# A change to a kernel

A Trainium2 kernel in raw Bass. Each change is traced through the code before it is run; then its result is given, and at the end why.

## The inputs

The reference program's inputs, by name, type and shape:

~~~text
L0_attn_x: float32 [4, 2048, 256]
L0_attn_Wq_down: float32 [256, 1024]
L0_attn_Wk_down: float32 [256, 1024]
L0_attn_Wv_down: float32 [256, 1024]
L0_attn_Wq_up_c: float32 [64, 8]
L0_attn_Wq_up_e: float32 [64, 8]
L0_attn_Wk_up_c: float32 [64, 8]
L0_attn_Wk_up_e: float32 [64, 8]
L0_attn_Wv_up: float32 [64, 16]
L0_attn_Wc: float32 [256, 256]
L0_ffn_W_fc: float32 [1024, 256]
L0_ffn_ln_w: float32 [1024]
L0_ffn_ln_b: float32 [1024]
L0_ffn_W_proj: float32 [256, 1024]
~~~

## The kernel

This version passes the check below. Parts that the changes do not touch are left out, as marked.

~~~python
import concourse.bass as bass
from concourse import mybir
from contextlib import ExitStack
fp32 = mybir.dt.float32
fp16 = mybir.dt.float16
bf16 = mybir.dt.bfloat16
ALU = mybir.AluOpType
ACT = mybir.ActivationFunctionType
AX = mybir.AxisListType
P = 128
B, T, C = 4, 2048, 256
H, L, DH = 16, 64, 16
HID = 1024
CC = C // P
HC = HID // P
CH = 512
# ... lines 17 to 31 left out
class Steps:
# ... lines 33 to 36 left out
    def done(self, instruction):
        self.n += 1
        instruction.then_inc(self.sem, 1)
    def wait(self):
        self.eng.wait_ge(self.sem, self.base + self.n)
# ... lines 42 to 49 left out
def make_weights(nc, io, w):
    with ExitStack() as ctx:
        def sb(name, shape, dt=fp32):
            return ctx.enter_context(nc.sbuf_tensor(name, shape, dt))
        def ps(name, shape, dt=fp32):
            return ctx.enter_context(nc.psum_tensor(name, shape, dt))
        def sem(name):
            return ctx.enter_context(nc.semaphore(name))
        down = [sb(f"w_down{m}", [P, CC, H * L]) for m in range(3)]
        downT = sb("w_downT", [P, H // 2, C])
        up = [sb(f"w_up{m}", [P, 16]) for m in range(3)]
        upd = [sb(f"w_upd{m}", [P, 2, DH]) for m in range(3)]
        foldT = sb("w_foldT", [P, 2, C])
        fc = sb("w_fc_raw", [P, HC, C])
        pj = sb("w_proj_raw", [P, CC, HID])
        pabs = sb("w_proj_abs", [P, CC, HID], fp16)
        fneg = sb("w_fneg", [P, HC, C], fp16)
        fter = sb("w_fter", [P, HC, C], fp16)
        pneg = sb("w_pneg", [P, CC, HID], fp16)
        pter = sb("w_pter", [P, CC, HID], fp16)
        ln = sb("w_ln", [P, 2, HC])
        lnn = sb("w_ln_normal", [P, 2, HC])
        lns = sb("w_ln_split", [P, 2, HC, 2], fp16)
        csum = sb("w_column_parts", [2, 2, C])
        lmax = sb("w_ln_max", [P, 2])
        lall = sb("w_ln_all", [P, 2])
# ... lines 76 to 81 left out
        ones = sb("w_ones", [P, P])
# ... lines 83 to 85 left out
        prec = sb("w_prec", [P, 3])
        qkrec = sb("w_qkrec", [P, 1])
        wqk = sb("w_qk_raw", [P, CC, 4 * P])
        wv = sb("w_v_raw", [P, CC, C])
        idh = sb("w_idh", [P, P], fp16)
        xn = sb("w_xn", [P, SUB, C])
# ... lines 92 to 97 left out
        tp = [ps(f"wp_t{i}", [P, CH]) for i in range(2)]
        fo = ps("wp_fo", [P, CH])
        fq = ps("wp_fq", [P, CH])
        th = [ps(f"wp_h{i}", [P, 1024], fp16) for i in range(2)]
        sm = ps("wp_s", [P, CH])
        xp = ps("wp_x", [P, CH])
# ... lines 104 to 111 left out
        s_dve = sem("w_dve_steps")
# ... lines 113 to 115 left out
        s_sum = sem("w_sum_ready")
        s_ter = sem("w_ternary_ready")
# ... lines 118 to 124 left out
        s_thr = sem("w_ternary_transposed_read")
        s_lmax = sem("w_ln_max_rows")
        s_lrow = sem("w_ln_max_row")
        s_ldiag = sem("w_ln_max_diag")
        s_lall = sem("w_ln_max_all")
        s_split = sem("w_ln_split_ready")
        s_cs = sem("w_column_sums")
        s_csr = sem("w_column_sums_read")
        s_cb = sem("w_column_sums_all")
# ... lines 134 to 144 left out
        s_xl = sem("w_xl_ready")
        block = ctx.enter_context(nc.Block())
        ups = [("Wq_up_c", "Wq_up_e"), ("Wk_up_c", "Wk_up_e"), ("Wv_up",)]
        UPD = (4, 8, 10)
        @block.sync
        def _(sp):
            x_v = io["x"].rearrange("(n s p) c -> n p s c", p=P, s=SUB)
            def load_down(m, name):
                sp.dma_start(down[m][:, :, :], io[name].rearrange("(a p) n -> p a n", p=P)).then_inc(s_down[m], 16)
            sp.dma_start(fc[:, :, :], io["W_fc"].rearrange("(p a) c -> p a c", a=HC)).then_inc(s_fc, 16)
            load_down(0, "Wq_down")
            sp.dma_start(pj[:, :, :], io["W_proj"].rearrange("(a p) h -> p a h", p=P)).then_inc(s_pj, 16)
            load_down(1, "Wk_down")
            sp.dma_start(w["X"][0][:, :, :], x_v[0]).then_inc(w["x_loaded"][0], 16)
            load_down(2, "Wv_down")
            sp.dma_start(w["cos"][:, :], io["cos"]).then_inc(s_rope, 16)
            sp.dma_start(w["sin"][:, :], io["sin"]).then_inc(s_rope, 16)
            sp.dma_start(w["X"][1][:, :, :], x_v[1]).then_inc(w["x_loaded"][1], 16)
            sp.wait_ge(s_rope, 32)
        @block.gpsimd
        def _(pool):
            pool.memset(w["ident"][:, :], 0.0).then_inc(s_pool, 1)
            pool.memset(idh[:, :], 0.0).then_inc(s_pool, 1)
            pool.wait_ge(s_pool, 2)
            for m in (w["ident"], idh):
                pool.affine_select(out=m[:, :], in_=m[:, :], compare_op=ALU.not_equal, fill=1.0, base=0,
                                   pattern=[[-1, P]], channel_multiplier=1).then_inc(s_const, 1)
            pool.memset(ones[:, :], 1.0).then_inc(s_const, 1)
            pool.memset(w["mhalf"][:, :], -0.5).then_inc(s_const, 1)
            pool.memset(w["strip"][:, :, :, :], 0.0).then_inc(s_pool, 1)
            pool.wait_ge(s_pool, 3)
            for k in range(2):
                pool.memset(w["strip"][:, k, :, k:k + 1], 1.0).then_inc(s_const, 1)
            pool.wait_ge(s_const, 6)
            pool.tensor_tensor(out=rstd[:, :], in0=ones[:, 0:SUB], in1=w["mhalf"][:, :], op=ALU.pow).then_inc(s_pool, 1)
            pool.wait_ge(s_stats, 1)
            pool.wait_ge(s_pool, 4)
            pool.tensor_tensor(out=rstd[:, :], in0=ve[:, :], in1=w["mhalf"][:, :], op=ALU.pow).then_inc(s_rstd, 1)
            pool.wait_ge(s_qkrec, 1)
            pool.tensor_tensor(out=w["qscale"][:, :], in0=qkrec[:, :], in1=w["mhalf"][:, 0:1], op=ALU.pow).then_inc(s_qscale, 1)
        @block.vector
        def _(dve):
            me = Steps(dve, s_dve, 0)
            def spread_up(m):
                dve.wait_ge(s_up[m], 16 * 2 * len(ups[m]))
                for half in range(2):
                    r = slice(64 * half, 64 * half + 64)
                    if m == 2:
                        dve.tensor_copy(upd[m][r, half, :], up[m][r, :]).then_inc(s_upd, 1)
                        continue
                    eo = up[m][r, 8:16].rearrange("p (d g) -> p g d", g=2)
                    dve.tensor_copy(upd[m][r, half, 0:8], up[m][r, 0:8]).then_inc(s_upd, 1)
                    dve.tensor_copy(upd[m][r, half, 8:16].rearrange("p (g d) -> p g d", g=2), eo).then_inc(s_upd, 1)
            def threshold(n):
                dve.wait_ge(s_sum, n + 1)
                me.done(dve.tensor_scalar(thr[:, n:n + 1], sm[:, n:n + 1], 0.5 / (HID * C), 0.5 * W_EPS, ALU.mult, ALU.add))
                me.wait()
                me.done(dve.tensor_scalar(nthr[:, n:n + 1], thr[:, n:n + 1], -1.0, None, ALU.mult))
                me.wait()
            def ternary(n, raw, neg, ter):
                flat = [t[:, :, :].rearrange("p a b -> p (a b)") for t in (raw, neg, ter)]
                me.done(dve.tensor_scalar(flat[1], flat[0], nthr[:, n:n + 1], None, ALU.is_lt))
                me.wait()
                dve.scalar_tensor_tensor(out=flat[2], in0=flat[0], scalar=thr[:, n:n + 1], in1=flat[1],
                                         op0=ALU.is_gt, op1=ALU.subtract).then_inc(s_ter, 1)
            def max_diagonal(k, turned, row, diag, ready):
                me.done(dve.tensor_reduce(out=row[0:k, :], in_=turned, axis=AX.X, op=ALU.max))
                me.wait()
                dve.tensor_scalar(diag[0:k, 0:k], w["ident"][0:k, 0:k], row[0:k, 0:1], None, ALU.mult).then_inc(ready, 1)
            def low_x(cc):
                dve.wait_ge(s_xh, cc + 1)
                dve.tensor_tensor(out=xl[:, cc, :], in0=xp[:, :], in1=xh[:, cc, :], op=ALU.subtract).then_inc(s_xl, 1)
            for m in range(3):
                me.done(dve.memset(upd[m][:, :, :], 0.0))
            dve.wait_ge(s_const, 2)
            me.done(dve.tensor_reduce(out=w["mean_cols"][:, :], in_=w["ident"][:, :].rearrange("p (a k) -> p k a", k=2), axis=AX.X,
                                      op=ALU.add))
            me.wait()
            me.done(dve.tensor_scalar(w["mean_cols"][:, :], w["mean_cols"][:, :], 2.0 / (STRIP * HID), None, ALU.mult))
            me.wait()
# ... lines 225 to 233 stand in the diff
            spread_up(1)
            spread_up(2)
            dve.wait_ge(w["x_loaded"][0], 16)
            for s in range(SUB):
                i = dve.bn_stats(st6[:, s, :], w["X"][0][:, s, :])
            me.done(i)
            me.wait()
            for s in range(SUB):
                i = dve.bn_aggr(mv[:, s, :], st6[:, s, :])
            me.done(i)
            me.wait()
            dve.tensor_scalar(ve[:, :], mv[:, :, 1], LN_EPS, None, ALU.add).then_inc(s_stats, 1)
            threshold(1)
            ternary(1, pj, pneg, pter)
            dve.wait_ge(s_rstd, 1)
            me.done(dve.scalar_tensor_tensor(out=nmr[:, :], in0=mv[:, :, 0], scalar=-1.0, in1=rstd[:, :],
                                             op0=ALU.mult, op1=ALU.mult))
            me.wait()
            for s in range(SUB):
                i = dve.tensor_scalar(xn[:, s, :], w["X"][0][:, s, :], rstd[:, s:s + 1], nmr[:, s:s + 1], ALU.mult, ALU.add)
# ... lines 254 to 259 stand in the diff
            dve.tensor_copy(w["wmax"][:, :], lall[:, 0:1])
            me.done(dve.reciprocal(lrec[:, :], lall[:, :]))
            me.wait()
            for k in range(2):
                me.done(dve.tensor_scalar(lnn[:, k, :], ln[:, k, :], lrec[:, k:k + 1], None, ALU.mult))
            me.wait()
            dve.tensor_copy(w["lnw"][:, :], lnn[:, 0, :])
            me.done(dve.tensor_copy(lns[:, :, :, 0], lnn[:, :, :]))
            me.wait()
            dve.tensor_tensor(out=lns[:, :, :, 1], in0=lnn[:, :, :], in1=lns[:, :, :, 0], op=ALU.subtract).then_inc(s_split, 1)
            raws = [wqk[:, :, 0:2 * P], wqk[:, :, 2 * P:4 * P], wv[:, :, :]]
            highs = [w["WQKh"][:, :, 0:2 * P], w["WQKh"][:, :, 2 * P:4 * P], w["WVh"][:, :, :]]
            lows = [w["WQKl"][:, :, 0:2 * P], w["WQKl"][:, :, 2 * P:4 * P], w["WVl"][:, :, :]]
            def row_max(m):
                dve.wait_ge(s_fqr, m + 1)
                dve.tensor_reduce(out=pmax[:, m:m + 1], in_=raws[m], axis=AX.XY, op=ALU.max, apply_absolute_value=True)\
                    .then_inc(s_pmax, 1)
            def turned_max(i, m0, k):
                dve.wait_ge(s_prow, i + 1)
                max_diagonal(k, sm[0:k, (2 + i) * P:(3 + i) * P], prow[i], pdiag[i], s_pdiag)
            def reciprocals(i, m0, k):
                dve.wait_ge(s_pall, i + 1)
                me.done(dve.tensor_scalar(w["pall"][:, m0:m0 + k], sm[:, 4 + m0:4 + m0 + k], 1e-30, None, ALU.max))
# ... lines 283 to 312 stand in the diff
            def load_up(m):
                for half in range(2):
                    for k, name in enumerate(ups[m]):
                        wide = io[name].shape[1]
                        act.dma_start(up[m][64 * half:64 * half + 64, k * wide:(k + 1) * wide],
                                      io[name]).then_inc(s_up[m], 16)
            def turned_evac(m):
                for k in range(4):
                    act.wait_ge(s_tp, 4 * m + k + 1)
                    if m and k == 0:
                        act.wait_ge(s_fo, m)
                    act.activation(downT[:, 2 * k:2 * k + 2, :],
                                   tp[k % 2][:, :].rearrange("p (a c) -> p a c", a=2), ACT.Copy).then_inc(s_tpr, 1)
            def folded_evac(m):
                act.wait_ge(s_fo, m + 1)
                if m:
                    act.wait_ge(s_fq, m)
                act.activation(foldT[:, :, :], fo[:, :].rearrange("p (a c) -> p a c", a=2), ACT.Copy).then_inc(s_for, 1)
            def weights_evac(m):
                act.wait_ge(s_fq, m + 1)
                if m == 2:
                    act.activation(wv[:, :, :], fq[:, :].rearrange("p (a c) -> p a c", a=2), ACT.Copy).then_inc(s_fqr, 1)
                    return
                scale = float(DH) ** -0.5 if m == 0 else 1.0
                base = m * 2 * P
                for cc in range(CC):
                    src = fq[:, cc * C:(cc + 1) * C].rearrange("p (h e) -> p h e", e=DH)
                    act.activation(wqk[:, cc, base:base + P].rearrange("p (h e) -> p h e", e=8),
                                   src[:, :, 0:8], ACT.Copy, scale=scale)
                    for g in range(2):
                        i = act.activation(
                            wqk[:, cc, base + P + 64 * g:base + P + 64 * (g + 1)].rearrange("p (h d) -> p h d", d=4),
                            src[:, :, 8 + 4 * g:12 + 4 * g], ACT.Copy, scale=scale)
                i.then_inc(s_fqr, 1)
            def high_x(cc):
                act.wait_ge(s_xT, cc + 1)
                act.activation(xh[:, cc, :], xp[:, :], ACT.Copy).then_inc(s_xh, 1)
            load_up(0)
            act.dma_start(ln[:, 0, :], io["ln_w"].rearrange("(p a) -> p a", a=HC)).then_inc(s_ln, 16)
            act.dma_start(ln[:, 1, :], io["ln_b"].rearrange("(p a) -> p a", a=HC)).then_inc(s_ln, 16)
            load_up(1)
            load_up(2)
            turned_evac(0)
            act.wait_ge(s_pj, 16)
            act.activation(pabs[:, :, :], pj[:, :, :], ACT.Abs, accum_out=asum[:, 1:2]).then_inc(s_asump, 1)
            folded_evac(0)
            for n in range(2):
                act.wait_ge(s_th, n + 1)
# ... lines 361 to 368 stand in the diff
                act.activation(w["WP"][:, 4 * n:4 * n + 4, :], th[n][:, :].rearrange("p (a c) -> p a c", a=4), ACT.Copy)\
                    .then_inc(s_thr, 1)
            high_x(1)
            turned_evac(2)
            folded_evac(2)
            weights_evac(2)
        @block.tensor
        def _(pe):
            def total(n):
                pe.matmul(sm[:, n:n + 1], lhsT=ones[:, :], rhs=asum[:, n:n + 1], start=True, stop=True).then_inc(s_sum, 1)
            def turn_down(m):
                pe.wait_ge(s_down[m], 16)
                for k in range(4):
                    if 4 * m + k >= 2:
                        pe.wait_ge(s_tpr, 4 * m + k - 1)
                    for a in range(2):
                        for cc in range(CC):
                            i = pe.transpose(tp[k % 2][:, a * C + cc * P:a * C + (cc + 1) * P],
                                             down[m][:, cc, (2 * k + a) * P:(2 * k + a + 1) * P], w["ident"][:, :])
                    i.then_inc(s_tp, 1)
            def fold(m):
                pe.wait_ge(s_upd, UPD[m])
                if m:
                    pe.wait_ge(s_for, m)
                n = 2 * DH
                for hp in range(H // 2):
                    if hp % 2 == 0:
                        pe.wait_ge(s_tpr, 4 * m + hp // 2 + 1)
                    q = hp % 4
                    i = pe.matmul(fo[n * q:n * (q + 1), (hp // 4) * C:(hp // 4 + 1) * C], lhsT=upd[m][:, :, :].rearrange("p a n -> p (a n)"),
                                  rhs=downT[:, hp, :], start=True, stop=True, tile_position=(0, n * q))
                i.then_inc(s_fo, 1)
            def turn_back(m):
                pe.wait_ge(s_for, m + 1)
                if m:
                    pe.wait_ge(s_fqr, m)
                for cc in range(CC):
                    for j in range(2):
                        i = pe.transpose(fq[:, cc * C + j * P:cc * C + (j + 1) * P], foldT[:, j, cc * P:(cc + 1) * P], w["ident"][:, :])
                i.then_inc(s_fq, 1)
            def transpose_fc():
                pe.wait_ge(s_ter, 1)
                for cc in range(CC):
                    for hc in range(HC):
                        i = pe.transpose(th[cc][:, hc * P:(hc + 1) * P], fter[:, hc, cc * P:(cc + 1) * P], idh[:, :])
                    i.then_inc(s_th, 1)
            def transpose_proj():
                pv = pter[:, :, :].rearrange("p a (q k) -> p a k q", k=HC)
                pe.wait_ge(s_ter, 2)
                for n in range(2):
                    pe.wait_ge(s_thr, n + 1)
                    for k in range(4):
                        for oc in range(2):
                            i = pe.transpose(th[n][:, k * C + oc * P:k * C + (oc + 1) * P], pv[:, oc, 4 * n + k, :], idh[:, :])
                    i.then_inc(s_th, 1)
            def transpose_x(cc):
                pe.wait_ge(s_xn, 1)
                if cc:
                    pe.wait_ge(s_xl, cc)
                for s in range(SUB):
                    i = pe.transpose(xp[:, s * P:(s + 1) * P], xn[:, s, cc * P:(cc + 1) * P], w["ident"][:, :])
                i.then_inc(s_xT, 1)
            pe.wait_ge(s_const, 3)
# ... lines 432 to 445 stand in the diff
            pe.wait_ge(s_ldiag, 1)
            pe.matmul(sm[:, 2:4], lhsT=ones[0:2, :], rhs=ldiag[:, :], start=True, stop=True).then_inc(s_lall, 1)
            transpose_proj()
            transpose_x(1)
            turn_down(2)
# ... lines 451 to 472 stand in the diff
            return ctx.enter_context(nc.sbuf_tensor(name, shape, dt))
        def sem(name):
            return ctx.enter_context(nc.semaphore(name))
        X, x_loaded = w["X"], w["x_loaded"]
        xn = sb("xn", [P, SUB, C])
        xh, xl = w["xh"], w["xl"]
        st6 = sb("st6", [P, SUB, 6])
        mv = sb("mv", [P, SUB, 2])
        ve = sb("ve", [P, SUB])
        rstd = sb("rstd", [P, SUB])
        nmr = sb("nmr", [P, SUB])
        part = [sb(f"part{i}", [P, PARTS, CH], fp16) for i in range(4)]
        rope = sb("rope", [P, CH])
        rot = sb("rot", [P, CH])
        Vs, R = w["Rt"]
        g = sb("g", [P, HC, 2, CH])
        gh = sb("gh", [P, HC, CH], fp16)
        gl = sb("gl", [P, HC, CH], fp16)
        strips = sb("strips", [P, CH])
        fst = sb("fst", [P, SUB, 2])
        fmm = sb("fmm", [P, SUB])
        fve = sb("fve", [P, SUB])
        frs = sb("frs", [P, SUB])
        frw = sb("frw", [P, SUB])
        ft = sb("ft", [P, SUB, C])
        xc = [sb(f"xc{i}", [P, SUB, C]) for i in range(2)]
        bank = [ctx.enter_context(nc.psum_tensor(f"bank{i}", [P, CH], fp32)) for i in range(8)]
        stats_ready = sem("stats_ready")
        rstd_ready = sem("rstd_ready")
        fvar_ready = sem("fvar_ready")
        frs_ready = sem("frs_ready")
        xn_ready = sem("xn_ready")
        xT_in_psum = sem("xT_in_psum")
        xT_ready = sem("xT_ready")
        xl_ready = sem("xl_ready")
        qk_ready = sem("qk_ready")
        high_ready = sem("high_ready")
        qk_read = sem("qk_read")
        part_ready = sem("part_ready")
        part_stored = sem("part_stored")
        v_ready = sem("v_ready")
        v_read = sem("v_read")
        v_stored = w["v_stored"]
        h_ready = sem("h_ready")
        h_read = sem("h_read")
        gh_ready = sem("gh_ready")
        g2_ready = sem("g2_ready")
        gl_ready = sem("gl_ready")
        strips_summed = sem("strips_summed")
        strips_ready = sem("strips_ready")
        xc_ready = sem("xc_ready")
        ffn_ready = sem("ffn_ready")
        ffn_read = sem("ffn_read")
        R_ready = sem("R_ready")
        R_stored = w["R_stored"]
        steps = sem("dve_steps")
        hidden_bank = [bank[i] for i in (6, 7)]
        strip_bank = bank[4]
        block = ctx.enter_context(nc.Block())
        x_v = io["x"].rearrange("(n s p) c -> n p s c", p=P, s=SUB)
        R_v = scr["R"].rearrange("(n s p) c -> n p s c", p=P, s=SUB)
        V_v = scr["V"].rearrange("n (t s p) c -> n t p s c", p=P, s=SUB)
        qk_v = [scr[m].rearrange("a b (h e) t -> a b h e t", e=DH) for m in ("Q", "K")]
        STORES = 2 * 3 * PARTS
        @block.sync
        def _(sp):
            grant(sp, (xl_ready, CC), (stats_ready, 1), (rstd_ready, 1), (xn_ready, 1), (xT_in_psum, CC), (xT_ready, CC),
                  (R_ready, 1), (R_stored, 16), (v_stored, 16), (part_stored, 16))
            def body(ch, par):
                sp.wait_ge(xn_ready, ch + 1)
                sp.wait_ge(xc_ready, ch + 1)
                if not isinstance(ch, int):
                    sp.dma_start(X[par][:, None, :, :], x_v[bass.ds(ch + 2, 1), :, :, :].rearrange("n p s c -> p n s c"))\
                        .then_inc(x_loaded[par], 16)
                b, t = ch // TC, ch % TC
                def store_part(m, tile):
                    if tile == 0:
                        sp.wait_ge(qk_read, ch * 4 + 2 * m + 1)
                    else:
                        sp.wait_ge(part_ready, ch * 2 + m + 1)
# ... lines 553 to 577 left out
        def _(pool):
            def rsqrt(out, in_):
                return pool.tensor_tensor(out=out[:, :], in0=in_[:, :], in1=w["mhalf"][:, :], op=ALU.pow)
            def add_constant(par, loaded):
                pool.wait_ge(x_loaded[par], loaded)
                pool.tensor_tensor(out=xc[par][:, :, :], in0=X[par][:, :, :],
                                   in1=w["CB"][:, None, :].to_broadcast([P, SUB, C]), op=ALU.add).then_inc(xc_ready, 1)
# ... lines 585 to 601 left out
        def _(dve):
            me = Steps(dve, steps, 13)
            spare = dve.alloc_register("spare_of_dve")
            def stats(x, loaded, count):
# ... lines 606 to 608 left out
                me.done(i)
# ... lines 610 to 612 left out
                me.done(i)
                me.wait()
                dve.tensor_scalar(ve[:, :], mv[:, :, 1], LN_EPS, None, ALU.add).then_inc(stats_ready, 1)
            def normalise(x, count):
                dve.wait_ge(rstd_ready, count)
                me.done(dve.scalar_tensor_tensor(out=nmr[:, :], in0=mv[:, :, 0], scalar=-1.0, in1=rstd[:, :],
                                                 op0=ALU.mult, op1=ALU.mult))
                me.wait()
                for s in range(SUB):
                    i = dve.tensor_scalar(xn[:, s, :], x[:, s, :], rstd[:, s:s + 1], nmr[:, s:s + 1],
                                          ALU.mult, ALU.add)
                i.then_inc(xn_ready, 1)
            def low_x(turn):
                for cc in range(CC):
                    dve.wait_ge(xT_ready, turn * CC + cc + 1)
                    dve.tensor_tensor(out=xl[:, cc, :], in0=bank[4 + cc][:, :], in1=xh[:, cc, :], op=ALU.subtract)\
                        .then_inc(xl_ready, 1)
            def low_g(ch, hc):
                dve.wait_ge(gh_ready, ch * HC + hc + 1)
                dve.scalar_tensor_tensor(out=gl[:, hc, :], in0=g[:, hc, 0, :], scalar=w["lnw"][:, hc:hc + 1],
                                         in1=gh[:, hc, :], op0=ALU.mult, op1=ALU.subtract).then_inc(gl_ready, 1)
            def read_plain(m, ch):
                dve.wait_ge(part_stored, ch * (16 * STORES) + 16)
                dve.wait_ge(high_ready, ch * 2 + m + 1)
                dve.scalar_tensor_tensor(out=part[2 * m][:, 1, :], in0=bank[2 * m][:, :], scalar=w["qscale"][:, 0:1],
                                         in1=part[2 * m][:, 0, :], op0=ALU.mult, op1=ALU.subtract).then_inc(qk_read, 1)
            def read_rotated(m, ch, t):
                src = bank[2 * m + 1]
                dve.wait_ge(qk_ready, ch * 4 + 2 * m + 2)
                dve.scalar_tensor_tensor(out=rope[:, :], in0=src[:, :], scalar=w["qscale"][:, 0:1], in1=w["cos"][:, t],
                                         op0=ALU.mult, op1=ALU.mult)
                for p0 in (0, 64):
                    i = dve.scalar_tensor_tensor(out=rot[64 - p0:128 - p0, :], in0=src[p0:p0 + 64, :],
                                                 scalar=w["qscale"][p0:p0 + 64, 0:1], in1=w["sin"][p0:p0 + 64, t],
                                                 op0=ALU.mult, op1=ALU.mult)
                i.then_inc(qk_read, 1)
            def split_rotated(m, ch):
                dst = part[2 * m + 1]
                dve.wait_ge(qk_read, ch * 4 + 2 * m + 2)
                me.done(dve.tensor_tensor(out=rope[:, :], in0=rope[:, :], in1=rot[:, :], op=ALU.add))
                me.wait()
                me.done(dve.tensor_copy(dst[:, 0, :], rope[:, :]))
                me.wait()
                dve.tensor_tensor(out=dst[:, 1, :], in0=rope[:, :], in1=dst[:, 0, :], op=ALU.subtract)\
                    .then_inc(part_ready, 1)
            dve.memset(xn[:, 0, 0:1], 0.0).then_inc(ffn_read, 4)
            def body(i2, par, last):
# ... lines 660 to 662 left out
                for hc in range(2):
                    low_g(ch, hc)
                if not last:
                    stats(X[1 - par], x_loaded[1 - par], i2 * 16 + 16 + 16 * par)
                for hc in range(2, 5):
                    low_g(ch, hc)
# ... lines 669 to 680 left out
                if not last:
                    low_x(ch + 1)
                split_rotated(1, ch)
                for s in range(SUB):
                    dve.wait_ge(ffn_ready, ch * 4 + s + 1)
                    me.done(dve.tensor_copy(fst[:, s, :], bank[s][:, C:C + 2]))
                    me.wait()
                    dve.scalar_tensor_tensor(out=ft[:, s, :], in0=w["NB"][:, :], scalar=fst[:, s, 0:1],
                                             in1=bank[s][:, 0:C], op0=ALU.mult, op1=ALU.add).then_inc(ffn_read, 1)
                me.done(dve.tensor_tensor(out=fmm[:, :], in0=fst[:, :, 0], in1=fst[:, :, 0], op=ALU.mult))
                me.wait()
                dve.scalar_tensor_tensor(out=fve[:, :], in0=fst[:, :, 1], scalar=LN_EPS, in1=fmm[:, :],
                                         op0=ALU.add, op1=ALU.subtract).then_inc(fvar_ready, 1)
                dve.wait_ge(frs_ready, ch + 1)
                me.done(dve.tensor_scalar(frw[:, :], frs[:, :], w["wmax"][:, 0:1], None, ALU.mult))
                me.wait()
# ... lines 697 to 699 left out
                for s in range(SUB):
                    i = dve.scalar_tensor_tensor(out=R[:, s, :], in0=ft[:, s, :], scalar=frw[:, s:s + 1],
                                                 in1=xc[par][:, s, :], op0=ALU.mult, op1=ALU.add)
# ... lines 703 to 711 left out
        def _(act):
# ... lines 713 to 723 left out
            def body(ch, last):
                for hc in range(HC + 1):
                    if hc < HC:
                        act.wait_ge(h_ready, ch * HC + hc + 1)
                        act.activation(g[:, hc, 0, :], hidden_bank[hc % 2][:, :], ACT.Gelu).then_inc(h_read, 1)
                    if hc:
                        act.wait_ge(h_read, ch * HC + hc + 2)
                        act.activation(gh[:, hc - 1, :], g[:, hc - 1, 0, :], ACT.Copy, scale=w["lnw"][:, hc - 1:hc])\
                            .then_inc(gh_ready, 1)
                        act.activation(g[:, hc - 1, 1, :], g[:, hc - 1, 0, :], ACT.Square).then_inc(g2_ready, 1)
                    if hc == 6:
# ... lines 735 to 748 left out
        def _(pe):
            def transposes(turn):
                pe.wait_ge(xn_ready, turn + 1)
                for cc in range(CC):
                    for s in range(SUB):
                        i = pe.transpose(bank[4 + cc][:, s * P:(s + 1) * P], xn[:, s, cc * P:(cc + 1) * P], w["ident"][:, :])
                    i.then_inc(xT_in_psum, 1)
            def down_projection(ch, s):
                pe.wait_ge(qk_read, ch * 4 + s + 1)
                for hc in range(HC):
                    for k, x in enumerate((gh, gl)):
                        pe.matmul(bank[s][:, 0:C], lhsT=x[:, hc, s * P:(s + 1) * P], rhs=w["WP"][:, hc, :],
                                  start=hc + k == 0, stop=hc + k == HC)
            def sum_strips(ch):
                pe.wait_ge(g2_ready, ch * HC + HC)
                for k in range(2):
                    for hc in range(HC):
                        q = hc % 4
                        i = pe.matmul(strip_bank[STRIP * q:STRIP * (q + 1), :], lhsT=w["strip"][:, k, :, :].rearrange("p a k -> p (a k)"),
                                      rhs=g[:, hc, k, :], start=hc + 4 * k < 4, stop=hc + 4 * k >= 8, tile_position=(0, STRIP * q))
# ... lines 769 to 777 left out
            def hidden_means(s):
                pe.matmul(bank[s][:, C:C + 2], lhsT=strips[:, s * P:(s + 1) * P], rhs=w["mean_cols"][:, :], start=True, stop=True)\
                    .then_inc(ffn_ready, 1)
            pe.matmul(bank[6][:, 0:1], lhsT=w["ident"][:, :], rhs=w["ident"][:, 0:1], start=True, stop=True)\
                .then_inc(h_read, 2)
            def body(ch, last):
                pe.wait_ge(xl_ready, ch * CC + CC)
                for hc in range(HC):
                    if hc >= HC // 2:
                        query_keys(ch, (hc - HC // 2) // 2, hc % 2)
                    pe.wait_ge(h_read, ch * HC + hc + 1)
                    for k, (cc, x) in enumerate(((0, xh), (1, xh), (0, xl), (1, xl))):
                        i = pe.matmul(hidden_bank[hc % 2][:, :], lhsT=w["WF"][:, cc, hc * P:(hc + 1) * P], rhs=x[:, cc, :],
# ... lines 791 to 795 left out
                pe.wait_ge(h_read, (ch + 1) * HC + 2)
                for k in range(2):
                    for a in range(2):
                        s = 2 * k + a
                        for cc in range(CC):
                            for n, (half, x) in enumerate((("WVh", xh), ("WVl", xh), ("WVh", xl))):
                                i = pe.matmul(hidden_bank[k][:, a * C:(a + 1) * C], lhsT=x[:, cc, s * P:(s + 1) * P],
# ... lines 803 to 805 left out
                pe.wait_ge(gl_ready, ch * HC + HC)
# ... lines 807 to 819 left out
ST, SM, PT = 2, 3, 8
# ... lines 821 to 964 left out
def attention(nc, io, w, scr):
    with ExitStack() as ctx:
        def sb(name, shape, dt=fp32):
            return ctx.enter_context(nc.sbuf_tensor(name, shape, dt))
        def sem(name):
            return ctx.enter_context(nc.semaphore(name))
# ... lines 971 to 977 left out
        ones = sb("ones_b", [P, CH], fp16)
# ... lines 979 to 991 left out
        Wc = sb("Wc", [P, CC, C])
# ... lines 993 to 998 left out
        sm = [ctx.enter_context(nc.psum_tensor(f"sm{i}", [P, CH], fp32)) for i in range(SM)]
# ... lines 1000 to 1047 left out
        def residual(g):
            if g < NCH - 2:
                return Rt[g % 2][:, :, :]
            n = SUB * C
# ... lines 1052 to 1061 left out
        def _(sp):
# ... lines 1063 to 1067 left out
            def place_ones(s):
                sp.wait_ge(kc_made, 1)
                for g in range(2):
                    sp.dma_start(K[s][ROW * g + KD:ROW * g + KD + 2, :, :], ones[:, 0:G * T // P]).then_inc(ones_placed[s], 16)
# ... lines 1072 to 1203 left out
        def _(pool):
# ... lines 1205 to 1210 left out
            pool.memset(ones[:, :], SHIFT).then_inc(ones_made, 1)
# ... lines 1212 to 1215 left out
            def difference_of_keys(quad, slot, loaded):
# ... lines 1217 to 1221 left out
                pool.tensor_tensor(out=apart[0][:, :, :], in0=K[slot][:, :, CH:2 * CH], in1=K[slot][:, :, 0:CH], op=ALU.subtract)\
                    .then_inc(apart_steps, 1)
                pool.wait_ge(kc_loaded, 16 * 6 * (quad + 1))
                pool.tensor_tensor(out=apart[1][:, :, :], in0=KC[:, :, CH:2 * CH], in1=KC[:, :, 0:CH], op=ALU.subtract)\
# ... lines 1226 to 1233 left out
                pool.tensor_scalar(apart[1][:, :, :], DK[slot][:, :, :], low_rows[:, 0:1], None, ALU.mult).then_inc(apart_steps, 1)
                pool.wait_ge(apart_steps, base + 5)
                pool.tensor_tensor(out=DK[slot][:, :, :], in0=apart[0][:, :, :], in1=apart[1][:, :, :], op=ALU.add).then_inc(differed, 1)
            def normalise(quad, half):
                pool.wait_ge(inverse_spread, 16 * G * (2 * quad + half + 1))
                y = Yc[quad // QB % 2][:, quad % QB // 2, WIDE * half:WIDE * (half + 1)]
                pool.tensor_tensor(out=y, in0=y, in1=spread[half][:, :], op=ALU.mult).then_inc(normed, 1)
            def normalise_late(n):
                y = Yc[(NQ - 1) // QB % 2][:, (NQ - 1) % QB // 2, WIDE:2 * WIDE]
                if n == 0:
                    pool.wait_ge(inverse_spread, 16 * G * (2 * NQ - 1))
                    pool.tensor_tensor(out=y[0:G * DH, CH:], in0=y[0:G * DH, CH:], in1=spread[1][0:G * DH, CH:], op=ALU.mult)\
                        .then_inc(normed, 1)
                else:
                    pool.wait_ge(normed, NQ)
                    pool.wait_ge(inverse_spread, 16 * G * 2 * NQ)
                    pool.tensor_tensor(out=y[:, 0:CH], in0=y[:, 0:CH], in1=spread[1][:, 0:CH], op=ALU.mult).then_inc(normed, 1)
# ... lines 1251 to 1285 left out
        def _(act):
# ... lines 1287 to 1322 left out
            act.activation(ynT[:, :], sm[((NQ - 1) % SLOTS * NE + e) % SM][:, :], ACT.Copy).then_inc(sm_read, 1)
        @block.vector
        def _(dve):
# ... lines 1326 to 1331 left out
            def split_rows(quad, slot, e, n, nth):
                rows = G * SUB * len(GROUPS[n])
                x = sm[(slot * NE + e) % SM][0:rows, 0:P]
# ... lines 1335 to 1337 left out
                dve.tensor_scalar(mh[n][:, :], x, -1.0 / SHIFT, None, ALU.mult).then_inc(mrow_hi, 1)
                dve.wait_ge(mrow_hi, quad * NG + nth + 1)
                dve.scalar_tensor_tensor(out=ml[n][:, :], in0=x, scalar=-1.0 / SHIFT, in1=mh[n][:, :], op0=ALU.mult, op1=ALU.subtract)\
# ... lines 1341 to 1344 left out
            def add(quad, slot, e, g, s):
                x = sm[(slot * NE + e) % SM]
# ... lines 1347 to 1351 left out
                dve.tensor_tensor(out=residual(g)[:, s, :], in0=residual(g)[:, s, :], in1=x[:, 0:C], op=ALU.add).then_inc(sm_read, 1)
            def take(quad, slot, e, last):
# ... lines 1354 to 1361 left out
                bank = sm[(slot * NE + e) % SM]
# ... lines 1363 to 1390 left out
            cols = w["ident"][:, :].rearrange("p (g k) -> p g k", g=2)[:, :, DH:2 * DH]
            dve.tensor_reduce(out=low_rows[:, :], in_=cols, axis=AX.XY, op=ALU.add).then_inc(apart_made, 1)
            dve.wait_ge(apart_made, 1)
            dve.tensor_scalar(low_rows[:, :], low_rows[:, :], -1.0, None, ALU.mult).then_inc(low_rows_made, 1)
# ... lines 1395 to 1419 left out
            turned = sm[(slot * NE + TURNED) % SM][:, :].rearrange("p (s h k) -> p s h k", s=SUB, h=G)
# ... lines 1421 to 1423 left out
            for s in range(SUB):
                own = yn[:, s, G * DH:].rearrange("p (h k) -> p h k", h=G)
                i = dve.tensor_tensor(out=own, in0=turned[:, s, :, 0:DH], in1=rec[:, s, :, None].to_broadcast([P, G, DH]), op=ALU.mult)
# ... lines 1427 to 1429 left out
            for k in range(2):
                x = sm[(slot * NE + LAST_OWN + k) % SM]
# ... lines 1432 to 1436 left out
        def _(pe):
            def project(dst, g, s, others=False):
                if g < 0:
                    pe.matmul(dst[:, 0:1], lhsT=w["ident"][:, :], rhs=w["ident"][:, 0:1], start=True, stop=True).then_inc(sm_ready, 1)
# ... lines 1441 to 1444 left out
                for a in range(CC):
                    r = slice(0, G * DH if others and a == CC - 1 else P)
                    i = pe.matmul(dst[:, 0:C], lhsT=Yc[g // TC % 2][r, a, t:t + P], rhs=Wc[r, a, :], start=a == 0, stop=a == CC - 1)
# ... lines 1448 to 1453 left out
            def fill(quad, slot, e):
                pe.wait_ge(sm_read, quad * NE + e + 1)
                dst = sm[(slot * NE + e) % SM]
# ... lines 1457 to 1460 left out
                if e == NE or SEQ[e][0] == "rows":
# ... lines 1462 to 1466 left out
                    pe.transpose(dst[:, 0:P], m[:, :], w["ident"][:, :]).then_inc(sm_ready, 1)
# ... lines 1468 to 1510 left out
            pe.matmul(pv[:, 0:1], lhsT=w["ident"][:, :], rhs=w["ident"][:, 0:1], start=True, stop=True).then_inc(exp_done, ST)
# ... lines 1512 to 1540 left out
            def late_bank(e):
                pe.wait_ge(sm_read, quad * NE + e + 1)
                return sm[(slot * NE + e) % SM]
            dst = late_bank(TURNED)
            pe.wait_ge(pv_read, NQ * TC + 1)
            for s in range(SUB):
                t = (TC - 1) * CH + s * P
                i = pe.transpose(dst[:, s * P:(s + 1) * P], Y[:, t:t + P], w["ident"][:, :])
            i.then_inc(sm_ready, 1)
            dst = late_bank(TURNED_BACK)
            for s in range(SUB):
                pe.wait_ge(yn_ready, s + 1)
                i = pe.transpose(dst[:, s * P:(s + 1) * P], yn[:, s, :], w["ident"][:, :])
            i.then_inc(sm_ready, 1)
            pe.wait_ge(sm_read, quad * NE + SM + TURNED_BACK + 1)
            for k in range(2):
                dst = late_bank(LAST_OWN + k)
                for a in range(2):
                    s = 2 * k + a
                    i = pe.matmul(dst[:, a * C:(a + 1) * C], lhsT=ynT[:, s * P:(s + 1) * P], rhs=Wc[:, CC - 1, :], start=True, stop=True)
                i.then_inc(sm_ready, 1)
def build(nc, io):
    scr = {
# ... lines 1564 to 1566 left out
        "R": nc.dram_tensor("scratch_r", (B * T, C), fp32).ap(),
        "L": nc.dram_tensor("scratch_l", (2 * NQ, G, WIDE), fp32).ap(),
        "I": nc.dram_tensor("scratch_i", (2 * NQ, G, WIDE), fp32).ap(),
    }
    with ExitStack() as ctx:
        w = {"ident": ctx.enter_context(nc.sbuf_tensor("ident", [P, P], fp32)),
             "Q0": ctx.enter_context(nc.sbuf_tensor("Q0", [P, G // 2, T], fp16)),
             "K0": ctx.enter_context(nc.sbuf_tensor("K0", [P, G // 2, T], fp16)),
             "qk_loaded0": ctx.enter_context(nc.semaphore("qk_loaded0")),
             "Rt": [ctx.enter_context(nc.sbuf_tensor(f"Rt{i}", [P, SUB, C], fp32)) for i in range(2)],
             "v_stored": ctx.enter_context(nc.semaphore("v_stored")),
             "R_stored": ctx.enter_context(nc.semaphore("R_stored"))}
        with ExitStack() as early:
            for name, shape, dt in (("mhalf", [P, SUB], fp32), ("mean_cols", [P, 2], fp32), ("strip", [P, 2, STRIP // 2, 2], fp32),
                                    ("WQKh", [P, CC, 4 * P], fp16), ("WQKl", [P, CC, 4 * P], fp16), ("qscale", [P, 1], fp32),
                                    ("pall", [P, 3], fp32),
                                    ("lnw", [P, HC], fp32), ("wmax", [P, 1], fp32),
                                    ("xh", [P, CC, CH], fp16), ("xl", [P, CC, CH], fp16),
                                    ("WVh", [P, CC, C], fp16), ("WVl", [P, CC, C], fp16), ("WF", [P, CC, HID], fp16), ("WP", [P, HC, C], fp16),
                                    ("NB", [P, C], fp32), ("CB", [P, C], fp32), ("cos", [P, T], fp32), ("sin", [P, T], fp32)):
                w[name] = early.enter_context(nc.sbuf_tensor("w" + name, shape, dt))
            w["X"] = [early.enter_context(nc.sbuf_tensor(f"x{i}", [P, SUB, C], fp32)) for i in range(2)]
# ... lines 1589 to 1622 left out
~~~

## The check

Each version is built for the chip and then run in the instruction-level simulator with its race detector on. The run must end, and the outputs must be finite and agree with the reference within bounds. A version can fail by a data race, a semaphore race, a deadlock, NaN or inf, wrong values, a read of memory that it has not written, or a refusal by the build. The simulator fills memory that was never written with NaN and refuses most reads of bytes that still belong to an earlier tile.

## Change 1, to the kernel above

~~~diff
--- before.py
+++ after.py
@@ -225,9 +225,9 @@
             dve.wait_ge(s_fc, 16)
             dve.tensor_reduce(out=asum[:, 0:1], in_=fc[:, :, :], axis=AX.XY, op=ALU.add,
                               apply_absolute_value=True).then_inc(s_asum, 1)
-            spread_up(0)
             threshold(0)
             ternary(0, fc, fneg, fter)
+            spread_up(0)
             dve.wait_ge(s_ln, 32)
             dve.tensor_reduce(out=lmax[:, :], in_=ln[:, :, :], axis=AX.X, op=ALU.max, apply_absolute_value=True)\
                 .then_inc(s_lmax, 1)
@@ -254,6 +254,7 @@
             i.then_inc(s_xn, 1)
             dve.wait_ge(s_lrow, 1)
             max_diagonal(2, sm[0:2, P:2 * P], lrow, ldiag, s_ldiag)
+            low_x(0)
             dve.wait_ge(s_lall, 1)
             me.done(dve.tensor_scalar(lall[:, :], sm[:, 2:4], 1e-30, None, ALU.max))
             me.wait()
@@ -283,30 +284,29 @@
                 me.wait()
                 me.done(dve.reciprocal(prec[:, m0:m0 + k], w["pall"][:, m0:m0 + k]))
                 me.wait()
-            def split(ms):
-                for m in ms:
-                    me.done(dve.tensor_scalar(highs[m], raws[m], prec[:, m:m + 1], None, ALU.mult))
-                me.wait()
-                for m in ms:
-                    dve.scalar_tensor_tensor(out=lows[m], in0=raws[m], scalar=prec[:, m:m + 1], in1=highs[m],
-                                             op0=ALU.mult, op1=ALU.subtract)
+            low_x(1)
             row_max(0)
-            low_x(0)
             row_max(1)
             turned_max(0, 0, 2)
-            low_x(1)
+            dve.wait_ge(s_cs, 1)
+            dve.tensor_copy(csum[:, :, :], xp[0:2, :].rearrange("p (k c) -> p k c", k=2)).then_inc(s_csr, 1)
             reciprocals(0, 0, 2)
             dve.tensor_tensor(out=qkrec[:, :], in0=prec[:, 0:1], in1=prec[:, 1:2], op=ALU.mult).then_inc(s_qkrec, 1)
-            split((0, 1))
+            for m in range(2):
+                me.done(dve.tensor_scalar(highs[m], raws[m], prec[:, m:m + 1], None, ALU.mult))
             row_max(2)
-            turned_max(1, 2, 1)
-            dve.wait_ge(s_cs, 1)
-            dve.tensor_copy(csum[:, :, :], tp[1][0:2, :].rearrange("p (k c) -> p k c", k=2)).then_inc(s_csr, 1)
+            me.wait()
+            for m in range(2):
+                dve.scalar_tensor_tensor(out=lows[m], in0=raws[m], scalar=prec[:, m:m + 1], in1=highs[m], op0=ALU.mult, op1=ALU.subtract)
+                if m == 0:
+                    turned_max(1, 2, 1)
             reciprocals(1, 2, 1)
-            split((2,))
+            me.done(dve.tensor_scalar(highs[2], raws[2], prec[:, 2:3], None, ALU.mult))
             dve.wait_ge(s_cb, 1)
-            dve.tensor_scalar(w["NB"][:, :], tp[0][:, 0:C], -1.0, None, ALU.mult)
-            dve.tensor_scalar(w["CB"][:, :], tp[0][:, C:2 * C], lall[:, 1:2], None, ALU.mult)
+            dve.tensor_scalar(w["NB"][:, :], fo[:, 0:C], -1.0, None, ALU.mult)
+            me.wait()
+            dve.scalar_tensor_tensor(out=lows[2], in0=raws[2], scalar=prec[:, 2:3], in1=highs[2], op0=ALU.mult, op1=ALU.subtract)
+            dve.tensor_scalar(w["CB"][:, :], fo[:, C:2 * C], lall[:, 1:2], None, ALU.mult)
             dve.wait_ge(s_qscale, 1)
         @block.scalar
         def _(act):
@@ -361,8 +361,8 @@
                 act.activation(w["WF"][:, n, :], th[n][:, :], ACT.Copy).then_inc(s_thr, 1)
             weights_evac(0)
             turned_evac(1)
+            folded_evac(1)
             high_x(0)
-            folded_evac(1)
             weights_evac(1)
             for n in range(2):
                 act.wait_ge(s_th, 3 + n)
@@ -432,14 +432,14 @@
             pe.wait_ge(s_asum, 1)
             total(0)
             turn_down(0)
-            pe.wait_ge(s_lmax, 1)
-            pe.matmul(sm[0:2, P:2 * P], lhsT=lmax[:, :], rhs=w["ident"][:, :], start=True, stop=True).then_inc(s_lrow, 1)
+            fold(0)
             pe.wait_ge(s_asump, 1)
             total(1)
-            fold(0)
             transpose_fc()
             turn_back(0)
             turn_down(1)
+            pe.wait_ge(s_lmax, 1)
+            pe.matmul(sm[0:2, P:2 * P], lhsT=lmax[:, :], rhs=w["ident"][:, :], start=True, stop=True).then_inc(s_lrow, 1)
             fold(1)
             transpose_x(0)
             turn_back(1)
@@ -451,22 +451,23 @@
             pe.wait_ge(s_pmax, 2)
             pe.matmul(sm[0:2, 2 * P:3 * P], lhsT=pmax[:, 0:2], rhs=w["ident"][:, :], start=True, stop=True).then_inc(s_prow, 1)
             fold(2)
+            pe.wait_ge(s_split, 1)
+            pe.wait_ge(s_thr, 4)
+            pe.wait_ge(s_xl, 2)
+            for k in range(2):
+                for hc in range(HC):
+                    i = pe.matmul(xp[0:2, k * C:(k + 1) * C], lhsT=lns[:, k, hc, :], rhs=w["WP"][:, hc, :], start=hc == 0, stop=hc == HC - 1)
+            i.then_inc(s_cs, 1)
+            turn_back(2)
             pe.wait_ge(s_pdiag, 1)
             pe.matmul(sm[:, 4:6], lhsT=ones[0:2, :], rhs=pdiag[0][:, :], start=True, stop=True).then_inc(s_pall, 1)
-            turn_back(2)
-            pe.wait_ge(s_split, 1)
-            pe.wait_ge(s_thr, 4)
-            for k in range(2):
-                for hc in range(HC):
-                    i = pe.matmul(tp[1][0:2, k * C:(k + 1) * C], lhsT=lns[:, k, hc, :], rhs=w["WP"][:, hc, :], start=hc == 0, stop=hc == HC - 1)
-            i.then_inc(s_cs, 1)
+            pe.wait_ge(s_csr, 1)
+            pe.matmul(fo[:, :], lhsT=ones[0:2, :], rhs=csum[:, :, :].rearrange("p k c -> p (k c)"), start=True, stop=True)\
+                .then_inc(s_cb, 1)
             pe.wait_ge(s_pmax, 3)
             pe.matmul(sm[0:1, 3 * P:4 * P], lhsT=pmax[:, 2:3], rhs=w["ident"][:, :], start=True, stop=True).then_inc(s_prow, 1)
             pe.wait_ge(s_pdiag, 2)
             pe.matmul(sm[:, 6:7], lhsT=ones[0:1, :], rhs=pdiag[1][0:1, 0:1], start=True, stop=True).then_inc(s_pall, 1)
-            pe.wait_ge(s_csr, 1)
-            pe.matmul(tp[0][:, :], lhsT=ones[0:2, :], rhs=csum[:, :, :].rearrange("p k c -> p (k c)"), start=True, stop=True)\
-                .then_inc(s_cb, 1)
 def project_and_feed_forward(nc, io, w, scr):
     with ExitStack() as ctx:
         def sb(name, shape, dt=fp32):
~~~

### Trace

1. The hunks in diff order.
- Vector: `spread_up(0)` moves behind `ternary(0)` (`s_upd`, `s_sum`, `s_ter`).
- Vector: `low_x(0)` moves to just after `max_diagonal(2, ...)` (`xp`, `s_xh`, `s_xl`).
- Vector tail: `low_x(1)` comes first. The `csum` copy reads `xp` instead of `tp[1]`, `split` is unrolled, and `NB` and `CB` read `fo` instead of `tp[0]`.
- Scalar: `folded_evac(1)` now precedes `high_x(0)`.
- Tensor: `fold(0)` precedes `total(1)`, and the `lmax` matmul into `sm[0:2, P:2 * P]` moves from before `total(1)` to after `turn_down(1)`.
- Tensor tail: the column sums go into `xp` behind `s_xl` 2, the broadcast goes into `fo`, and both move earlier.

2. Does the later `spread_up(0)` starve `fold(0)`? `fold(0)` waits for `s_upd` 4. For m = 0 the loop makes two halves of two copies, so 4 increments; m = 1 brings 8 and m = 2 brings 10, matching `UPD`. In front of it, Vector waits for `s_sum` 1, which `total(0)` gives before `turn_down(0)` and `fold(0)`. The memsets of `upd` are covered by the `me.wait()` calls after `mean_cols`. No cycle arises here.

3. Does the early part of the Tensor queue run through? `total(1)` waits for `s_asump` 1, which Scalar gives after `turned_evac(0)`, fed by `turn_down(0)`. `transpose_fc` needs `s_ter` 1, which `ternary(0)` gives. `turn_back(0)` needs `s_for` 1, from `folded_evac(0)`. `turn_down(1)` needs `s_tpr` 3 to 6; Scalar reaches `turned_evac(1)` after the two `th` reads and `weights_evac(0)` at `s_fq` 1. `s_lmax` 1 depends only on `s_ln` and earlier Vector work. It runs through.

4. Scalar order: `folded_evac(1)` waits for `s_fo` 2 and `s_fq` 1. `fold(1)` stands on Tensor before `transpose_x(0)`, so this evacuation does not need `high_x(0)`. Then `high_x(0)` takes `s_xT` 1, and `weights_evac(1)` takes `s_fq` 2 from `turn_back(1)`, which needs `s_for` 2 and `s_fqr` 1. These are all given in order.

5. Does `low_x(0)` before `s_lall` lock Vector? It waits for `s_xh` 1, hence `s_xT` 1, hence `s_xn` 1, and that increment stands above on Vector. Tensor reaches `transpose_x(0)` after the `s_lrow` matmul and `fold(1)`. Vector's earlier `s_lrow` wait is met by the same stretch of queue. `transpose_x(1)` takes `s_xl` 1, and `low_x(1)` takes `s_xh` 2 after Scalar's two proj evacuations. `transpose_proj` uses `s_ter` 2 and `s_thr` 1 and 2. This closes.

6. The column sums in `xp`: the last readers of `xp` are `high_x(1)` and `low_x(1)`. `low_x(1)` waits for `s_xh` 2, and `pe.wait_ge(s_xl, 2)` stands before the first matmul, so both reads are over. `WP` is covered by `s_thr` 4 and `lns` by `s_split` 1. Vector reads `xp[0:2, :]` only after `s_cs` 1. Each k group sets `start` in one bank, but group 0 has finished before group 1 clears the bits, so no partial sum is lost.

7. The broadcast in `fo`: `folded_evac(2)` is the last reader of `fo`. `turn_back(2)` waits for `s_for` 3 and precedes the broadcast. `csum` is covered by `s_csr` 1. `NB` and `CB` read `fo` after `s_cb` 1. The width is 512 fp32, one bank.

8. The unrolled split: the two `highs` are counted by `me.done`, and the `me.wait()` after `row_max(2)` covers them. `lows[0]` and `lows[1]` follow. `reciprocals(1, 2, 1)` ends in `me.wait()`, so `prec[:, 2:3]` is complete before `highs[2]`; the wait behind the `NB` instruction covers `highs[2]` before `lows[2]`.

9. The tail's waits: `s_cs` needs `fold(2)`, `s_upd` 10 and `s_tpr` 12, all independent of the blocked Vector copy. `s_prow` 1 precedes `fold(2)`, and `turned_max(0)` gives `s_pdiag` 1. `s_pall` 1, `s_csr` 1, `s_pmax` 3, `s_prow` 2 and `s_pdiag` 2 then follow in compatible orders.

10. The bank `sm` is shared by all the small matmuls, so each Tensor write there is paired with the Vector reads. `total(0)` to `threshold(0)` goes by `s_sum` 1. `total(1)` follows `fold(0)`, whose `s_upd` 4 wait is met only after `threshold(0)` has passed its `me.wait()`. That pair is ordered.

11. Next, the moved matmul `pe.matmul(sm[0:2, P:2 * P], lhsT=lmax ...)` against `threshold(1)`, which reads `sm[:, 1:2]`. Previously Tensor issued this matmul before `total(1)`, so `s_sum` 2 implied that it had completed, since the Trainium skill's "TensorE: Matmul & The Clock Gate" says matmuls complete in program order. Now `s_sum` 2 comes from `total(1)` with `transpose_fc`, `turn_back(0)` and `turn_down(1)` between it and the moved matmul. Vector's wait no longer covers it.

12. Is the pair closed in the other direction? Before the matmul, Tensor waits for `s_ter` 1, `s_for` 1, `s_down[1]`, `s_tpr` up to 6 and `s_lmax` 1. The Vector increments among these, or behind Scalar's, are the `asum` reduce, `ternary(0)`, `spread_up(0)` and the `lmax` reduce, all above `threshold(1)`. Vector between `s_lmax` and `threshold(1)` waits on `s_up`, `x_loaded[0]` and its own steps, none of them given by the matmul. `s_lrow` is awaited only after `xn`. Nothing orders the two.

13. The bytes differ: columns 128 to 255 against column 1. The bank and quadrant 0 are the same, since the write covers partitions 0 and 1 and the read covers all 128. "PSUM — Partial Sum Buffer" in the Trainium skill states that a TensorE write and a VectorE read of one bank and quadrant at once collide, even on disjoint columns.

14. The other `sm` writes: the `s_lall` matmul waits for `s_ldiag`; the `s_prow` 1 matmul waits for `s_pmax` 2, behind the `lall` read; the `s_pall` 1 matmul waits for `s_pdiag` 1. The second `s_prow` matmul waits for `s_pmax` 3, and `row_max(2)` is behind the read in `reciprocals(0)`. These are ordered.

15. Weighing: the deadlock suspicions close, and the moved banks `xp` and `fo` are guarded. One unordered pair remains, the `lmax` matmul against the `threshold(1)` read in bank `sm`. No data is corrupted by overlap of bytes, so the forecast rests on the detector treating the bank as the unit. If it needs an actual overlap in time, a short read and a short matmul may miss each other. A data race by bank conflict is the expected first failure.

Verdict before the run: it fails with a data race (chance of passing: 24 in 100).

### Result

The version failed with a data race.

~~~text
PsumBankConflict: PSUM bank conflict (core 0): DVE READ(wp_s) and the earlier PE WRITE(wp_s) both use PSUM bank 6, partitions 0-31, and nothing orders them: the earlier instruction is PE instruction #63 and engine DVE is only synchronized with PE instructions through #26.
Prior Instruction I-369 :  PE Matmult wait:S[w_ln_max_rows]>=1 out=[dt.float32@wp_s_set+128:[[512, 2], [1, 128]]] in=[dt.float32@ident_set:[[128, 128], [1, 128]], dt.float32@w_ln_max_set:[[2, 128], [1, 2]]] start_tensor_calc=True stop_tensor_calc=True tile_size=(128, 32) tile_position=(0, 0)  update:S[w_ln_max_row]++1
Current Instruction I-134 : DVE TensorScalarPtr wait:S[w_sum_ready]>=2 out=[dt.float32@w_thr_set+1:[[2, 128], [1, 1]]] in=[dt.float32@wp_s_set+1:[[512, 128], [1, 1]], 0.0000019073486328125, 0.0000005] op0=AluOpType.mult reverse0=False op1=AluOpType.add reverse1=False apply_transpose=False is_tensor_scalar_addr=False is_scalar_tensor_tensor=False is_tensor_tensor_scan=False negate_second_output=False  update:S[w_dve_steps]++1
~~~

## Trying a fix

Steps 11 to 13 found it: PE instruction #63 is the `lmax` matmul into `sm` (bank 6, partitions 0-31), I-134 is `threshold(1)`, and DVE's synchronization through #26 comes from `total(1)`. The matmul must follow that read; `transpose_x(0)`'s `s_xn` wait supplies this.

~~~diff
--- before.py
+++ after.py
@@ -439,8 +439,8 @@
             turn_back(0)
             turn_down(1)
+            fold(1)
+            transpose_x(0)
             pe.wait_ge(s_lmax, 1)
             pe.matmul(sm[0:2, P:2 * P], lhsT=lmax[:, :], rhs=w["ident"][:, :], start=True, stop=True).then_inc(s_lrow, 1)
-            fold(1)
-            transpose_x(0)
             turn_back(1)
             pe.wait_ge(s_ldiag, 1)
~~~

`s_xn` rises only after `threshold(1)` has passed its `me.wait()`, so the matmul follows the read. No cycle forms: Vector raises `s_xn` before it waits for `s_lrow`, and `transpose_x(0)` needs neither `s_lrow` nor `s_ldiag`. The other `sm` writes and the reuse of `xp` and `fo` are ordered by their semaphores. What remains is a fault resting on left-out lines or hidden behind this first message. Chance of passing: 91 in 100.

The patched version passed the check.

The pass confirms that the moved matmul is now ordered behind the `threshold(1)` read, in the simulator and not on a chip. The patch cures the fault and keeps the change. "The matmul must follow that read" is too strong: completing before `total(1)` would also order the pair. Given up is overlap: `max_diagonal(2, ...)` now waits for `fold(1)` and `transpose_x(0)` too. No other printed place needs mending.

## Why change 1 failed

The rule comes from the message and the Trainium skill's "PSUM — Partial Sum Buffer": an engine pair touching one bank and quadrant must be ordered, even on different columns. In the first passing kernel the matmul preceded `total(1)`, so `s_sum` 2 covered it.

A run of the failing version on a chip could go wrong: if the accesses overlap in time, the skill page gives `PSUM_COLLISION`, status 1004, and mostly wrong read data. Not run on a chip.

The trace in hindsight. The forecast was right. Step 11 decided it, step 12 ruled out the opposite order, and step 13 placed both accesses in one bank and quadrant. The result settles the doubt in step 15: the checker reports an unordered pair in one bank although the columns differ. The failing run reports only this pair, and the patched version passes with the `xp` and `fo` moves that steps 6 and 7 closed.

To carry over. When an access to a PSUM bank moves past the instruction whose semaphore orders it with another engine's access to the same bank and 32-partition quadrant, check that the two are still ordered, even on disjoint columns. For that pair, a later place on the queue is safe if a wait in front of it already proves that the other access is over.
